# A change to a kernel

A Trainium2 kernel in raw Bass. Each change is traced through the code before it is run; then its result is given, and at the end why.

## The inputs

From the reference program:

~~~python
kernel_name = 'mk_adaln_d1_jaxref_r4_d2d41f'
~~~

The reference program's inputs, by name, type and shape:

~~~text
L0_attn_X: float32 [4, 512, 512]
L0_attn_W_in: float32 [512, 1536]
L0_attn_b_in: float32 [1536]
L0_attn_W_out: float32 [512, 512]
L0_attn_b_out: float32 [512]
L0_attn_gamma: float32 [512]
L0_attn_beta: float32 [512]
L0_ffn_W_up: float32 [512, 512]
L0_ffn_W_down: float32 [512, 512]
L0_ffn_W_gate: float32 [8, 512]
L0_ffn_W_expert: float32 [512, 512]
L0_c: float32 [4, 512]
L0_wmod: float32 [512, 3072]
~~~

## The kernel

This version passes the check below. Parts that the changes do not touch are left out, as marked.

~~~python
import concourse.bass as bass
from concourse import mybir
from contextlib import ExitStack
P = 128
B, S, D = 4, 512, 512
NT = S // P
NC = D // P
ROT = D // 4
NE = 8
NCOMP = 6
EPS = 1e-5
MIN_GATE = 0.25
IDENTITY_WEIGHT = 0.5
COL_GAMMA, COL_BETA, COL_BQ, COL_C, COL_WG = 0, NC, 2 * NC, 3 * NC, 3 * NC + NC * B
COLS = COL_WG + NC * NE
WK, WV, WQ, WO = range(4)
WUP, WEXP, WDOWN = WK, WV, WQ
W_SLOT = {WK: 0, WQ: 1, WO: 2}
X_PAIR, Y_PAIR = (2, 3), (0, 1)
Q_BANKS = ((0, 1, 4, 5),) + ((4, 5, 0, 1),) * (B - 1)
U_BANKS = (4, 5)
E_PAIRS = ((2, 3), (0, 1), (2, 3), (0, 1))
# ... lines 23 to 28 stand in the diff
    f32 = mybir.dt.float32
    f32r = mybir.dt.float32r
    ALU = mybir.AluOpType
    ACT = mybir.ActivationFunctionType
    x_rows = X.rearrange("b (t p) d -> (b t) p d", p=P)
    out_rows = out.rearrange("b (t p) d -> (b t) p d", p=P)
    x_batch = X.rearrange("b (t p) d -> b p t d", p=P)
    out_batch = out.rearrange("b (t p) d -> b p t d", p=P)
# ... lines 37 to 39 left out
    with ctx:
        def sb(name, shape, dt=f32):
            return ctx.enter_context(nc.sbuf_tensor(name, shape, dt))
        def sem(name):
            return ctx.enter_context(nc.semaphore(name))
# ... lines 45 to 66 left out
        acc = sb("acc", [P, D + 2 * ROT])
        sc0 = prod[:, 0:D].rearrange("p (k m) -> p k m", k=NC)
        rows = v_sb[0:64, 0, :]
        mod_raw, mod_abs, mod_sign, gate_rows = (xs[:, (3 * NT + i) * D:(3 * NT + i + 1) * D] for i in range(4))
        col = sb("col", [P, COLS])
        idn = sb("idn", [P, P])
        half = sb("half", [P, 2])
# ... lines 74 to 81 left out
        row_bias = xsum[0:64, 0:1]
# ... lines 83 to 86 left out
        xmv = sb("xmv", [P, NT, 2])
        xve = sb("xve", [P, NT])
        xrs = sb("xrs", [P, NT])
# ... lines 90 to 105 left out
        tex = sb("tex", [P, NT, 2])
        tsum = sb("tsum", [P, NT])
        trec = sb("trec", [P, NT])
        trw = sb("trw", [P, NT, 2])
        rsum = sb("rsum", [P, NT])
        ps = ctx.enter_context(nc.psum_tensor("ps", [P, 8, 512], f32))
        col_in = sem("col_in")
# ... lines 113 to 119 stand in the diff
        wkv_in = [[sem(f"wkv_in{k}{i}") for i in range(2)] for k in range(NC)]
        w_in = [sem(f"w_in{i}") for i in range(7)]
        row_out = sem("row_out")
        ca_in = sem("ca_in")
        ga_in = sem("ga_in")
        gb_in = [sem(f"gb_in{b}") for b in range(B)]
# ... lines 126 to 131 stand in the diff
        sign_s, gate_s = sem("sign_s"), sem("gate_s")
        modt_ps, col_sb = sem("modt_ps"), sem("col_sb")
        t0_full = sem("t0_full")
        whi_k, whi_v = sem("whi_k"), sem("whi_v")
        whi = sem("whi")
        wlo = sem("wlo")
        wlo_q = sem("wlo_q")
        wlo_k, wlo_v = sem("wlo_k"), sem("wlo_v")
        wlo_out = sem("wlo_out")
# ... lines 141 to 150 left out
        xst_s, xmv_s, xve_s, xrs_s = (sem(n) for n in ("xst_s", "xmv_s", "xve_s", "xrs_s"))
# ... lines 152 to 182 left out
        def tok(b, t):
            return slice((b * NT + t) * D, (b * NT + t + 1) * D)
# ... lines 185 to 197 left out
        def e_out(b, t, part):
            return ps[:, e_pair(b, t)[0]:e_pair(b, t)[0] + 2, part]
        E_PART, G_PART = slice(0, D // 2), slice(D // 2, HALF_E)
        def x_slot(b):
            return xs[:, b * NT * D:(b + 1) * NT * D]
# ... lines 203 to 219 left out
            return t_bank(b + 1, 0)
        def before_on_pair(b, t):
            n = b * NT + t
            while n > 0:
                n -= 1
                if set(kv_pair(n // NT, n % NT)) == set(kv_pair(b, t)):
                    return n
# ... lines 227 to 232 stand in the diff
        w_raw = (stage[:, 0, :], stage[:, 1, :], stage[:, 1, :], stage[:, 0, :], stage[:, 1, :], stage[:, 0, :], stage[:, 1, :])
        @block.sync
        def _(sp):
            sp.dma_start(col[:], cols).then_inc(col_in, 16)
# ... lines 237 to 249 stand in the diff
            sp.dma_start(x_slot(1).rearrange("p (t d) -> p t d", t=NT), x_batch[1]).then_inc(x_in, 16)
            sp.dma_start(bkv_bc[:].rearrange("p a d -> p (a d)"), brow[0:1, 0:2 * D].to_broadcast([P, 2 * D])).then_inc(const_in, 16)
            sp.dma_start(rot_sb[:], rot).then_inc(const_in, 16)
            def load_x(b):
                if b > 1:
                    sp.wait_ge(x_in, (b - 1) * 16)
                sp.dma_start(x_slot(b).rearrange("p (t d) -> p t d", t=NT), x_batch[b]).then_inc(x_in, 16)
            def load_modulation(b):
                if b > 1:
                    sp.wait_ge(h1_s, b * NT)
                sp.dma_start(ca_bc[:], mod_rows[ROW_CA, b:b + 1, :].to_broadcast([P, D])).then_inc(ca_in, 16)
                sp.dma_start(sa_bc[:], mod_rows[ROW_SA, b:b + 1, :].to_broadcast([P, D])).then_inc(ca_in, 16)
# ... lines 262 to 270 left out
            sp.wait_ge(mod_sb, 1)
            sp.dma_start(mod_rows[ROW_CA], rows[0:B, :]).then_inc(row_out, 16)
            sp.dma_start(mod_rows[ROW_SA], rows[32:32 + B, :]).then_inc(row_out, 16)
            load_component(0)
            sp.wait_ge(row_out, 32)
            load_modulation(1)
            load_component(2)
            sp.wait_ge(wlo_k, NC)
            load_component(3)
            sp.wait_ge(wlo_v, NC)
            sp.dma_start(w_raw[2], w[2]).then_inc(w_in[2], 16)
            sp.dma_start(bo_bc[:], brow[0:1, 2 * D:3 * D].to_broadcast([P, D])).then_inc(bo_in, 16)
# ... lines 283 to 288 stand in the diff
            sp.wait_ge(gate_out, 32)
            for b in range(B):
                sp.dma_start(gate_bc[:, b * D:(b + 1) * D],
# ... lines 292 to 302 stand in the diff
            sp.wait_ge(wlo, 1)
            sp.dma_start(w_raw[6], w[6]).then_inc(w_in[6], 16)
            load_gate_b(B - 1)
            for i in range((B - 1) * NT):
                sp.wait_ge(out_s, i + 1)
                sp.dma_start(out_rows[i], xs[:, i * D:(i + 1) * D]).then_inc(out_dma, 16)
            for i, (t, part, _) in enumerate(LAST_PARTS):
                sp.wait_ge(last_out, i + 1)
                sp.dma_start(out_rows[(B - 1) * NT + t][:, part], xs[:, tok(B - 1, t)][:, part]).then_inc(out_dma, 16)
            sp.wait_ge(out_dma, ((B - 1) * NT + len(LAST_PARTS)) * 16)
        @block.gpsimd
        def _(pool):
            def power(dst, src, n, s):
# ... lines 316 to 324 stand in the diff
            def shift_h0(t):
                rstd_h(0, t, 1)
                pool.wait_ge(hrs_s, t + 1)
                pool.wait_ge(nmu_s, t + 1)
                nc.gpsimd.tensor_tensor(hnm[:, t:t + 1], nmu[:, t:t + 1], hrs[:, t:t + 1], ALU.mult).then_inc(hnm_s, 1)
            def out_weight(k):
                raw = w_raw[3][:, k * D:(k + 1) * D]
                if k == 0:
                    pool.wait_ge(w_in[3], 16)
                nc.gpsimd.tensor_copy(w_hi_of(WO, k), raw).then_inc(whi_out, 1)
                pool.wait_ge(whi_out, k + 1)
                nc.gpsimd.tensor_tensor(w_lo_of(WO, k), raw, w_hi_of(WO, k).bitcast(f32), ALU.subtract).then_inc(wlo_out, 1)
# ... lines 337 to 340 left out
            def low_chunk(i, k, s):
                nc.gpsimd.tensor_tensor(w_lo_of(W_ORDER[i], k), w_raw[i][:, k * D:(k + 1) * D],
                                        w_hi_of(W_ORDER[i], k).bitcast(f32), ALU.subtract).then_inc(s, 1)
            def low_expert(k):
                pool.wait_ge(whi, EXP_HI)
                nc.gpsimd.tensor_tensor(e_cols(wv_lo, k), halves(w_raw[5][:, k * D:(k + 1) * D]),
                                        e_cols(wv_hi, k).bitcast(f32), ALU.subtract).then_inc(wlo_expert, 1)
            def low_part(i, hi_ready, counts, s):
                for k in range(NC):
                    pool.wait_ge(hi_ready, counts[k])
                    low_chunk(i, k, s)
            def low_kv(i, k):
                pool.wait_ge(whi_v if i else whi_k, k + 1)
                low_chunk(i, k, wlo_v if i else wlo_k)
            def low_q(k):
                pool.wait_ge(whi, 1)
                low_chunk(2, k, wlo_q)
            def weight(b, t):
                n = b * NT + t
                pool.wait_ge(nsq_s, n * 2 + 2)
                wait(pool, wgt_s, n - 1)
                power(rnm[:, t % 2, :], nsq[:, t % 2, :], 2, rnm_s)
                pool.wait_ge(rnm_s, n + 1)
# ... lines 364 to 366 left out
            def x2_out(b, t):
# ... lines 368 to 371 left out
                nc.gpsimd.tensor_tensor(xs[:, tok(b, t)], xs[:, tok(b, t)], h, ALU.add).then_inc(x2_pool, 1)
            def base(g, t):
                pool.wait_ge(z_s, g * NT + t + 1)
                h = h_row_of(g, t)
                nc.gpsimd.tensor_tensor(h, h, bo_bc[:], ALU.add).then_inc(base_s, 1)
# ... lines 377 to 383 left out
            def attention(b):
# ... lines 385 to 401 left out
                else:
# ... lines 403 to 405 left out
                    if b == 1:
                        pool.wait_ge(ga_in, B * 16)
# ... lines 408 to 411 left out
                        scale_rows(b + 1, 3)
                    weight(b, 1)
                    if b + 2 < B:
                        rstd_x(b + 2)
                    rstd_h(b + 1, 0, NT)
                    weight(b, 2)
                    weight(b, 3)
# ... lines 419 to 424 stand in the diff
                if b < B - 1:
                    for t in range(NT):
                        base(b + 1, t)
                else:
                    pool.wait_ge(gate_hi, 1)
# ... lines 430 to 447 stand in the diff
                attention(b)
            rstd_h(B + 1, 0, NT)
            x2_out(B - 1, 2)
            x2_out(B - 1, 3)
            low_part(6, whi, (4,) * NC, wlo_down)
            for g in range(B + 2, 2 * B):
                rstd_h(g, 0, NT)
        @block.scalar
        def _(act):
            def split_hi(i):
                act.wait_ge(w_in[i], 16)
# ... lines 459 to 462 left out
                if i == 5:
                    nc.scalar.activation(wv_hi[:].rearrange("p k (h c) -> p (k h) c", h=2)[:, :, 0:D // 2],
                                         w_raw[i].rearrange("p (k c) -> p k c", c=D // 2), ACT.Copy).then_inc(whi, 1)
                    nc.scalar.activation(gate_cols(wv_hi), gate_w, ACT.Copy).then_inc(gate_hi, 1)
                else:
                    nc.scalar.activation(w3_hi[:, W_SLOT[W_ORDER[i]]].rearrange("p k n -> p (k n)"), w_raw[i], ACT.Copy).then_inc(whi, 1)
            def norm_sums(b, t):
                n = b * NT + t
                wait(act, rnm_s, n - 1)
                k_rows, v_rows = ps[:, kv_pair(b, t)[0], :], v_sb[:, t % 2, :]
# ... lines 473 to 477 left out
            def split_hi_kv(i, k):
                act.wait_ge(wkv_in[k][i], 16)
                nc.scalar.activation(w_hi_of(W_ORDER[i], k), w_raw[i][:, k * D:(k + 1) * D],
                                     ACT.Copy).then_inc(whi_v if i else whi_k, 1)
            def t0_evac(t):
                act.wait_ge(t_ps, t + 1)
                bank = ps[:, T_BANKS[t % 2], :]
                for c in range(NC):
                    part = bank[:, c * P:(c + 1) * P]
                    nc.scalar.activation(part, part, ACT.Identity, bias=col[:, COL_BETA + c:COL_BETA + c + 1],
                                         scale=col[:, COL_GAMMA + c:COL_GAMMA + c + 1]).then_inc(t0_full, 1)
                act.wait_ge(t0_full, (t + 1) * NC)
                nc.scalar.activation(t_hi[:, 0, :, t * P:(t + 1) * P], bank.rearrange("p (c s) -> p c s", c=NC),
                                     ACT.Copy).then_inc(t_his, 1)
            def x_sums():
                act.wait_ge(x_in, (B - 1) * 16)
                for t in range(NT):
                    wait(act, xsum_s, t)
                    nc.scalar.activation(xjunk[:], xs[:, tok(B - 1, t)], ACT.Identity,
                                         accum_out=xsum[:, t:t + 1]).then_inc(xsum_s, 1)
            def x_squares():
                act.wait_ge(xmn_s, 1)
                for t in range(NT):
                    act.wait_ge(xsum_s, NT + t)
                    nc.scalar.activation(xjunk[:], xs[:, tok(B - 1, t)], ACT.Square, bias=xmn[:, t:t + 1],
                                         accum_out=xss[:, t:t + 1]).then_inc(xsum_s, 1)
            def normalise_x1(t):
                act.wait_ge(t_ps, t + 1)
                act.wait_ge(xnm_s, 1)
                nc.scalar.activation(z[:, t, :], xs[:, tok(1, t)], ACT.Identity, bias=xnm[:, t:t + 1],
                                     scale=xrs[:, t:t + 1]).then_inc(xn_s, 1)
            def normalise_x(g):
                act.wait_ge(t_ps, g * NC)
                act.wait_ge(xnm_s, g)
                for t in range(NT):
                    nc.scalar.activation(z[:, t, :], xs[:, tok(g, t)], ACT.Identity, bias=xnm[:, t:t + 1],
                                         scale=xrs[:, t:t + 1]).then_inc(xn_s, 1)
            def normalise(g, t0, n):
                act.wait_ge(hnm_s, g * NT + t0 + n)
                if t0 == 0:
                    wait(act, t_ps, g * NC)
                for t in range(t0, t0 + n):
                    src = h_row_of(g, t) if g < B else xs[:, tok(g - B, t)]
                    nc.scalar.activation(z[:, t, :], src, ACT.Identity, bias=hnm[:, t:t + 1],
                                         scale=hrs[:, t:t + 1]).then_inc(z_s, 1)
            def t_evac(g, c):
                n = g * NC + c
                act.wait_ge(t_ps, n + 1)
                whole = ps[:, t_bank(g, c), :]
                if g >= B:
                    j = (g - B) * NC + c
                    scale, bias = cb_col[:, j:j + 1], sb_col[:, j:j + 1]
                else:
                    scale, bias = col[:, COL_GAMMA + c:COL_GAMMA + c + 1], col[:, COL_BETA + c:COL_BETA + c + 1]
                nc.scalar.activation(whole, whole, ACT.Identity, bias=bias, scale=scale).then_inc(t_full, 1)
                act.wait_ge(t_full, n + 1 - NC)
                nc.scalar.activation(t_hi[:, g % 2, c, :], whole, ACT.Copy).then_inc(t_his, 1)
            def q_evac(b, c):
# ... lines 536 to 539 left out
                whole = ps[:, Q_BANKS[b][c], :]
                nc.scalar.activation(whole, whole, ACT.Identity,
                                     bias=ab_col[:, c:c + 1], scale=a_col[:, c:c + 1]).then_inc(q_full, 1)
                act.wait_ge(q_full, n + 1)
                nc.scalar.activation(g_hi[:, c, :], whole, ACT.Copy).then_inc(q_his, 1)
            def u_evac(b, c):
                act.wait_ge(u_ps, b * NC + c + 1)
                nc.scalar.activation(g_hi[:, c, :], ps[:, U_BANKS[c % 2], :], ACT.Relu).then_inc(u_his, 1)
# ... lines 548 to 555 left out
            def first_attention():
                t0_evac(3)
# ... lines 558 to 560 left out
                act.wait_ge(mod_ps, 2)
                nc.scalar.activation(mod_abs, ps[:, MOD_BANK, :], ACT.Abs, scale=2.0).then_inc(abs_s, 1)
                act.wait_ge(abs_s, 1)
                nc.scalar.activation(mod_raw, ps[:, MOD_BANK, :], ACT.Copy).then_inc(mod_row_s, 1)
                normalise(1, 0, 2)
                norm_sums(0, 2)
                normalise(1, 2, 2)
# ... lines 568 to 570 left out
            def attention(b):
# ... lines 572 to 579 left out
                if b < B - 1:
                    normalise(b + 1, 0, 2)
                norm_sums(b, 2)
                if b < B - 1:
                    normalise(b + 1, 2, 2)
                else:
                    normalise(B, 0, NT)
                norm_sums(b, 3)
                if b == B - 1:
                    split_hi(5)
                for c in range(NC):
                    t_evac(b + 1, c)
                if b + 2 < B:
                    normalise_x(b + 2)
            act.wait_ge(col_in, 16)
            nc.scalar.activation(sc_t[:, 0, :], col[:, COL_C:COL_C + NC * B], ACT.Exp, scale=-1.0).then_inc(c_exp, 1)
# ... lines 596 to 615 stand in the diff
            normalise_x1(1)
            normalise(0, 3, 1)
            normalise_x1(2)
            first_attention()
            for b in range(1, B):
                attention(b)
            def ffn(b):
                last = b == B - 1
                for t in range(2):
                    e_logits(b, t)
                    e_evac(b, t)
                    if b > 0 and not last:
                        normalise(b + B + 1, 2 * t, 2)
                e_logits(b, 2)
                e_logits(b, 3)
                if b == 0:
                    normalise(B + 1, 0, NT)
# ... lines 633 to 648 left out
        def _(dve):
            v = nc.vector
            def split_lo(i):
                dve.wait_ge(whi, 3)
                r = W_ORDER[i]
                v.tensor_tensor(w3_lo[:, W_SLOT[r]].rearrange("p k n -> p (k n)"), w_raw[i],
                                w3_hi[:, W_SLOT[r]].rearrange("p k n -> p (k n)").bitcast(f32), ALU.subtract).then_inc(wlo, 1)
# ... lines 656 to 662 left out
            def x_aggr(g):
                for t in range(NT):
                    dve.wait_ge(xst_s, g * NT + t + 1)
                    v.bn_aggr(xmv[:, t, :], xst[:, t, :]).then_inc(xmv_s, 1)
                dve.wait_ge(xmv_s, g * NT + NT)
                v.tensor_scalar(xve[:], xmv[:, :, 1], EPS, None, ALU.add).then_inc(xve_s, 1)
            def x_mean():
                dve.wait_ge(xsum_s, NT)
                v.tensor_scalar(xmn[:], xsum[:], -1.0 / D, None, ALU.mult).then_inc(xmn_s, 1)
            def x_var():
# ... lines 673 to 679 stand in the diff
                else:
                    dve.wait_ge(xmn_s, 1)
                    v.tensor_tensor(xnm[:], xmn[:], xrs[:], ALU.mult).then_inc(xnm_s, 1)
            def h_row(g, t):
                n = g * NT + t
                h = h_row_of(g, t)
                dve.wait_ge(scaled_s, n + 1 - NT)
                if t == 0:
                    dve.wait_ge(ca_in, g * 32)
                v.tensor_tensor(h, h, sa_bc[:], ALU.add).then_inc(h1_s, 1)
# ... lines 690 to 697 left out
            def h_aggr(g, t0, n):
# ... lines 699 to 702 left out
                v.tensor_scalar(hve[:, t0:t0 + n], hmv[:, t0:t0 + n, 1], EPS, None, ALU.add).then_inc(hve_s, n)
# ... lines 704 to 707 left out
            def t0_split(t):
                dve.wait_ge(t_his, t + 1)
                at = slice(t * P, (t + 1) * P)
                v.tensor_tensor(t_lo[:, 0, :, at], ps[:, T_BANKS[t % 2], :].rearrange("p (c s) -> p c s", c=NC),
                                t_hi[:, 0, :, at].bitcast(f32), ALU.subtract).then_inc(t_los, 1)
            def t_split(g, c):
                dve.wait_ge(t_his, g * NC + c + 1)
                v.tensor_tensor(t_lo[:, g % 2, c, :], ps[:, t_bank(g, c), :], t_hi[:, g % 2, c, :].bitcast(f32),
                                ALU.subtract).then_inc(t_los, 1)
            def kv_rows(b, t):
# ... lines 718 to 720 left out
                v.tensor_tensor(ps[:, k_bank, :], ps[:, k_bank, :], bkv_bc[:, 0, :], ALU.add).then_inc(kb_s, 1)
                wait(dve, nsq_s, (n - 1) * 2)
                v.tensor_tensor(v_sb[:, t % 2, :], ps[:, v_bank, :], bkv_bc[:, 1, :], ALU.add).then_inc(kv_sb, 1)
            def kv_products(b, t):
                n = b * NT + t
                k, val = ps[:, kv_pair(b, t)[0], :], v_sb[:, t % 2, :]
# ... lines 727 to 729 left out
                turned = ps[:, kv_pair(b, t)[1], :]
# ... lines 731 to 734 left out
                v.tensor_tensor(turned[:, 2 * ROT:3 * ROT], cross[:, 0:ROT], turned[:, 0:ROT], ALU.add).then_inc(krot, 1)
                dve.wait_ge(kprod, n + 1)
                v.tensor_tensor(turned[:, ROT:2 * ROT], prod[:, 0:ROT], prod[:, ROT:2 * ROT], ALU.subtract).then_inc(krot, 1)
# ... lines 738 to 740 left out
            def kv_sum(b, t):
# ... lines 742 to 744 left out
                if t == 0:
                    wait(dve, a_ps, b)
                    v.tensor_scalar(acc[:], prod[:], wgt[:, 0:1], None, ALU.mult).then_inc(kacc, 1)
                else:
                    dve.wait_ge(kacc, n)
                    v.scalar_tensor_tensor(acc[:], prod[:], wgt[:, t % 2:t % 2 + 1], acc[:],
                                           ALU.mult, ALU.add).then_inc(kacc, 1)
            def a_pairs(b):
                dve.wait_ge(kacc, b * NT + NT)
                blocks = acc[:].rearrange("p (g i r) -> p g i r", g=3, i=2)
                v.tensor_tensor(fold, blocks[:, 0:3:2, 0, :], blocks[:, 0:3:2, 1, :], ALU.add).then_inc(afold, 1)
                dve.wait_ge(afold, b * 3 + 1)
                v.tensor_tensor(pair[:, 0, :], fold[:, 0, :], fold[:, 1, :], ALU.add).then_inc(afold, 1)
                v.tensor_tensor(pair[:, 1, :], fold[:, 0, :], fold[:, 1, :], ALU.subtract).then_inc(afold, 1)
            def a_evac(b):
                dve.wait_ge(a_ps, b + 1)
                v.tensor_scalar(a_col[:], ps[:, sum_bank(b), 0:NC], 1.0 - IDENTITY_WEIGHT, IDENTITY_WEIGHT,
                                ALU.mult, ALU.add).then_inc(a_sb, 1)
                dve.wait_ge(a_sb, b + 1)
                v.tensor_tensor(ab_col[:], a_col[:], col[:, COL_BQ:COL_BQ + NC], ALU.mult).then_inc(ab_sb, 1)
            def q_split(b, c):
                dve.wait_ge(q_his, b * NC + c + 1)
                v.tensor_tensor(g_lo[:, c, :], ps[:, Q_BANKS[b][c], :], g_hi[:, c, :].bitcast(f32),
                                ALU.subtract).then_inc(q_los, 1)
            def o_evac(b, t):
# ... lines 770 to 773 left out
                v.tensor_tensor(h, ps[:, Q_BANKS[b][t], :], h, ALU.add).then_inc(o_y, 1)
            def x2_out(b, t):
# ... lines 776 to 779 left out
                v.tensor_tensor(xs[:, tok(b, t)], xs[:, tok(b, t)], h, ALU.add).then_inc(x2_dve, 1)
# ... lines 781 to 787 left out
            def first_attention():
# ... lines 789 to 794 left out
                t0_split(2)
                kv_products(0, 0)
                kv_sum(0, 0)
                h_row(1, 0)
                kv_rows(0, 1)
                h_row(1, 1)
                t0_split(3)
                h_stats(1, 0)
                h_stats(1, 1)
                h_aggr(1, 0, 2)
                kv_products(0, 1)
# ... lines 806 to 812 stand in the diff
                h_stats(1, 3)
                h_aggr(1, 2, 2)
                mod_cols()
                kv_rows(0, 3)
                h_shift(1, 2, 2)
                kv_products(0, 2)
                kv_sum(0, 2)
                kv_products(0, 3)
                t_split(1, 0)
                kv_sum(0, 3)
                t_split(1, 1)
                a_pairs(0)
                t_split(1, 2)
# ... lines 826 to 831 stand in the diff
                        x_row_stats(2, c)
                if b == 1:
                    x_aggr(2)
                kv_rows(b, 0)
# ... lines 836 to 848 stand in the diff
                    h_aggr(B, 0, NT)
                kv_rows(b, 1)
                if b == 1:
# ... lines 852 to 857 stand in the diff
                    h_row(b + 1, 3)
                    h_stats(b + 1, 2)
                    h_stats(b + 1, 3)
                    h_aggr(b + 1, 0, NT)
                else:
                    h_shift(B, 0, NT)
                kv_sum(b, 1)
# ... lines 865 to 879 left out
            v.memset(half[:, 0:1], 1.0).then_inc(cst, 1)
            v.memset(half[:, 1:2], 0.5).then_inc(cst, 1)
# ... lines 882 to 886 left out
            v.tensor_scalar(sc_t[:, 1, :], sc_t[:, 0, :], 1.0, None, ALU.add).then_inc(c_steps, 1)
            dve.wait_ge(c_steps, 1)
            v.reciprocal(sc_t[:, 2, :], sc_t[:, 1, :]).then_inc(c_steps, 1)
            dve.wait_ge(c_steps, 2)
            first = col[:, COL_C:COL_C + NC * B].rearrange("p (k b) -> p k b", k=NC)[:, :, 0:1]
            v.tensor_tensor(sc0, sc_t[:, 2, :].rearrange("p (k b) -> p k b", k=NC)[:, :, 0:1].to_broadcast([P, NC, P]),
                            first.to_broadcast([P, NC, P]), ALU.mult).then_inc(c_steps, 1)
# ... lines 894 to 907 stand in the diff
                v.scalar_tensor_tensor(h_row_of(0, t), xs[:, tok(0, t)], xmv[:, t, 0:1], ps[:, 2, :],
                                       ALU.subtract, ALU.mult).then_inc(scaled0_s, 1)
            def h_aggr0(t):
# ... lines 911 to 917 stand in the diff
                h = h_row_of(0, t)
# ... lines 919 to 930 stand in the diff
                dve.wait_ge(modt_ps, 1)
                turned = ps[:, MODT_BANK, :].rearrange("p (c j b) -> p j b c", c=NC, j=4)
                v.tensor_scalar(cb_col[:].rearrange("p (b c) -> p b c", c=NC), turned[:, 2, 0:B, :], 1.0, None,
# ... lines 934 to 964 stand in the diff
                for t in range(NT):
                    dve.wait_ge(lg_s, b * NT + t + 1)
                    v.max(top8[:, t, :], lg[:, t, :]).then_inc(top_s, 1)
                dve.wait_ge(top_s, b * 5 + 4)
                v.tensor_tensor(tdif[:], top8[:, :, 0:2], top8[:, :, 0:1].to_broadcast([P, NT, 2]),
                                ALU.subtract).then_inc(top_s, 1)
            def routing_sum(b):
                dve.wait_ge(ex_s, b + 1)
                v.tensor_tensor(tsum[:], tex[:, :, 0], tex[:, :, 1], ALU.add).then_inc(lg_sum, 1)
# ... lines 974 to 979 left out
                v.tensor_tensor(rsum[:], trw[:, :, 0], trw[:, :, 1], ALU.add).then_inc(rsum_s, 1)
            def u_split(b, c):
                dve.wait_ge(u_his, b * NC + c + 1)
                v.scalar_tensor_tensor(g_lo[:, c, :], ps[:, U_BANKS[c % 2], :], 0.0, g_hi[:, c, :].bitcast(f32),
                                       ALU.max, ALU.subtract).then_inc(u_los, 1)
# ... lines 985 to 989 left out
            def add_experts(t):
# ... lines 991 to 994 left out
                v.tensor_tensor(x, x, y, ALU.add).then_inc(eg_s, 1)
            def d_evac_last(i):
# ... lines 997 to 999 left out
                v.tensor_tensor(y, ps[:, bank, part], gate_bc[:, (B - 1) * D:][:, part], ALU.mult).then_inc(d_y, 1)
                dve.wait_ge(d_y, (B - 1) * NT * 2 + i + 1)
                dve.wait_ge(eg_s, 2 * t + 2)
                v.tensor_tensor(x, x, y, ALU.add).then_inc(last_out, 1)
            def d_evac(b, t):
# ... lines 1005 to 1007 left out
                v.scalar_tensor_tensor(halves(y), expert(b, t), rsum[:, t:t + 1], halves(ps[:, D_BANKS[t % 2], :]),
                                       ALU.mult, ALU.add).then_inc(d_y, 1)
# ... lines 1010 to 1012 left out
                v.tensor_tensor(xs[:, tok(b, t)], xs[:, tok(b, t)], y, ALU.add).then_inc(out_s, 1)
# ... lines 1014 to 1045 left out
            finish_rows(B - 1)
            h_shift(B + 1, 0, NT)
            for b in range(B):
                ffn(b)
        @block.tensor
        def _(pe):
            mm = nc.tensor.matmul
            def three(dst, l_hi, l_lo, r_hi, r_lo, start, stop):
# ... lines 1054 to 1059 stand in the diff
                    last = mm(ps[:, bank, :], sc0[:, k, :], src[:, k * D:(k + 1) * D], start=(k == 0), stop=(k == NC - 1))
                last.then_inc(bc_ps, 1)
            def mod_pair(ks):
                for k in ks:
                    for j, src in enumerate((x_slot(2), x_slot(3))):
                        last = mm(ps[32 * j:32 * j + 32, ROW_BANK, :], sc[:, k * B:k * B + 32],
                                  src[:, k * D:(k + 1) * D], start=(k == 0), stop=(k == NC - 1),
                                  tile_position=(0, 32 * j))
                if ks[-1] == NC - 1:
                    last.then_inc(mod_ps, 1)
            def mod_rest():
                for comp, _ in MODS:
# ... lines 1072 to 1074 left out
                for k in range(NC):
                    for j in range(4):
                        last = mm(ps[32 * j:32 * j + 32, MOD_BANK, :], sc[:, k * B:k * B + 32],
                                  MODS[j][1][:, k * D:(k + 1) * D], start=(k == 0), stop=(k == NC - 1),
                                  tile_position=(0, 32 * j))
                last.then_inc(mod_ps, 1)
            def mod_turn():
                pe.wait_ge(mod_row_s, 1)
                for c in range(NC):
                    last = nc.tensor.transpose(ps[:, MODT_BANK, c * P:(c + 1) * P], mod_raw[:, c * P:(c + 1) * P], idn[:])
                last.then_inc(modt_ps, 1)
            def transposes0(t):
                pe.wait_ge(z_s, t + 1)
                wait(pe, t_los, t - 1)
                for c in range(NC):
                    last = nc.tensor.transpose(ps[:, T_BANKS[t % 2], c * P:(c + 1) * P], z[:, t, c * P:(c + 1) * P], idn[:])
                last.then_inc(t_ps, 1)
            def transposes(g, c):
# ... lines 1093 to 1101 left out
                for t in range(NT):
                    last = nc.tensor.transpose(ps[:, t_bank(g, c), t * P:(t + 1) * P], z[:, t, c * P:(c + 1) * P], idn[:])
                last.then_inc(t_ps, 1)
            def kv_tile(b, t):
                prior = before_on_pair(b, t)
                if prior is not None:
                    pe.wait_ge(kv_sb, prior + 1)
                    pe.wait_ge(krot, prior * 3 + 3)
                if b > 0 and t == 2:
                    pe.wait_ge(o_y, (b - 1) * NT + NT)
                if b == 0 and t == 2:
# ... lines 1113 to 1120 stand in the diff
                        pe.wait_ge(t_los, t + 1)
                    if b > 0 and t == 0:
                        pe.wait_ge(t_los, b * NC + max(k + 1, 2))
                    lo, hi = t_lo[:, b % 2, k, t * P:(t + 1) * P], t_hi[:, b % 2, k, t * P:(t + 1) * P]
                    for bank, r, split in zip(banks, (WK, WV), (wlo_k, wlo_v)):
                        if b > 0 and t == 0 and k == 0 and r == WV:
                            pe.wait_ge(a_sb, b)
                        if t == 0:
                            pe.wait_ge(split, k + 1)
                        last = three(ps[:, bank, :], hi, lo, w_hi_of(r, k), w_lo_of(r, k), k == 0, k == NC - 1)
                last.then_inc(kv_ps, 1)
            def feature_chunk(g, bank, r, c, s):
                for k in range(NC):
                    if r == WQ and g == 0 and c == 0:
                        pe.wait_ge(wlo_q, k + 1)
                    last = three(ps[:, bank, :], w_hi_of(r, k)[:, c * P:(c + 1) * P], w_lo_of(r, k)[:, c * P:(c + 1) * P],
                                 t_hi[:, g % 2, k, :], t_lo[:, g % 2, k, :], k == 0, k == NC - 1)
                last.then_inc(s, 1)
            def a_sums(b):
                pe.wait_ge(afold, b * 3 + 3)
                pe.wait_ge(t_los, (b + 1) * NC + (1 if b < B - 1 else 3))
                a = ps[:, sum_bank(b), :]
                mm(a[:, 0:1], pair[:, 0, :], half[:, 1:2], start=True, stop=True)
                mm(a[:, 1:2], pair[:, 1, :], half[:, 1:2], start=True, stop=True)
                mm(a[:, 2:3], acc[:, 2 * P:3 * P], half[:, 0:1], start=True, stop=True)
                mm(a[:, 3:4], acc[:, 3 * P:4 * P], half[:, 0:1], start=True, stop=True).then_inc(a_ps, 1)
            def out_rows_of(b):
                for t in range(NT):
                    for k in range(NC):
                        if t == 0:
                            pe.wait_ge(q_los, b * NC + k + 1)
                            pe.wait_ge(wlo_out, k + 1)
                        done = three(ps[:, Q_BANKS[b][t], :], g_hi[:, k, t * P:(t + 1) * P], g_lo[:, k, t * P:(t + 1) * P],
                                     w_hi_of(WO, k), w_lo_of(WO, k), k == 0, k == NC - 1)
                    done.then_inc(o_ps, 1)
            def attention(b):
                kv_tile(b, 0)
                if b > 0:
                    out_rows_of(b - 1)
                for t in range(1, NT):
                    if b == 0 and t == 1:
                        pe.wait_ge(h1_s, NT)
                    kv_tile(b, t)
                    if b == 0 and t == 2:
                        mod_rest()
# ... lines 1166 to 1173 stand in the diff
                        wait(pe, o_y, (b - 1) * NT + (NT if b == 1 else c + 1))
                    else:
                        pe.wait_ge(kv_sb, b * NT + 3)
                        pe.wait_ge(krot, (b * NT + 3) * 3)
                    feature_chunk(b, Q_BANKS[b][c], WQ, c, q_ps)
                    if c == 1:
                        transposes(b + 1, 0)
                        transposes(b + 1, 1)
                    if c == 2:
# ... lines 1183 to 1196 stand in the diff
                if t >= 2:
                    pe.wait_ge(lg_s, b * NT + t - 1)
                    pe.wait_ge(es_s, b * NT + t - 1)
                elif b > 0:
                    pe.wait_ge(es_s, (b - 1) * NT + t + 3)
                for k in range(NC):
                    if t == 0:
# ... lines 1204 to 1208 left out
                    for h, bank in enumerate(e_pair(b, t)):
                        at = slice(h * HALF_E, (h + 1) * HALF_E)
                        done = three(ps[:, bank, 0:HALF_E], t_h, t_l, wv_hi[:, k, at], wv_lo[:, k, at], k == 0, k == NC - 1)
                done.then_inc(e_ps, 1)
            def ffn(b):
# ... lines 1214 to 1235 left out
                whole = [(t, slice(0, D), D_BANKS[t % 2]) for t in range(NT)]
                for i, (t, part, bank) in enumerate(LAST_PARTS if last else whole):
# ... lines 1238 to 1244 left out
                    for k in range(NC):
                        if i == 0 and k == NC - 1:
                            pe.wait_ge(u_los, b * NC + NC)
                        done = three(ps[:, bank, part], g_hi[:, k, t * P:(t + 1) * P], g_lo[:, k, t * P:(t + 1) * P],
# ... lines 1249 to 1255 left out
def layout(inputs):
# ... lines 1257 to 1262 left out
    w_in = a["L0_attn_W_in"].reshape(D, 3, D)[:, :, perm]
    b_in = a["L0_attn_b_in"].reshape(3, D)[:, perm]
    w = [w_in[:, 1], w_in[:, 2], w_in[:, 0], a["L0_attn_W_out"][perm, :],
# ... lines 1266 to 1294 left out
~~~

## The check

Each version is built for the chip and then run in the instruction-level simulator with its race detector on. The run must end, and the outputs must be finite and agree with the reference within bounds. A version can fail by a data race, a semaphore race, a deadlock, NaN or inf, wrong values, a read of memory that it has not written, or a refusal by the build. The simulator fills memory that was never written with NaN and refuses most reads of bytes that still belong to an earlier tile. The race detector takes semaphore waits and drains, with what follows from them, as order. Queue order serves between TensorE's matmuls and transposes, except in the row-tile case below; on another engine it does not order a compute instruction's write after an earlier compute instruction's read, whatever the distance. It also counts as data races, when nothing orders them, two engines on one PSUM bank and 32-partition quadrant, reads included; two matmuls from different row tiles of one tiling mode into one bank and quadrant; and two Pool instructions in which different Q7 cores both read or both write the same 16 partitions, the cores being counted from each operand's start partition. A wait on an engine's compute instruction covers its earlier compute instructions. Most reads of SBUF or PSUM bytes last written under another tensor's name are refused, padding included.

## Change 1, to the kernel above

~~~diff
--- before.py
+++ after.py
@@ -23,6 +23,7 @@
 ROW_BANK, MOD_BANK, MODT_BANK = 4, 0, 1
 D_BANKS = (4, 5)
 T_BANKS = (6, 7)
+IDLE_BANK = 7
 FIRST_PAIRS = (Y_PAIR, X_PAIR, (4, 5))
 HALF_E = D // 2 + NE // 2
 def build(nc, X, cols, ident, rot, w, wmod, brow, out):
@@ -113,7 +114,7 @@
         const_in = sem("const_in")
         bo_in = sem("bo_in")
         x_in = sem("x_in")
-        x0_in = [sem(f"x0_in{i}") for i in range(2)]
+        x0_in = [sem(f"x0_in{i}") for i in range(3)]
         wm_in = [sem(f"wm_in{i}") for i in range(NCOMP)]
         ca_w = [sem(f"ca_w{k}") for k in range(NC)]
         sa_w = [sem(f"sa_w{k}") for k in range(NC)]
@@ -126,6 +127,7 @@
         cst = sem("cst")
         c_exp = sem("c_exp")
         c_steps = sem("c_steps")
+        idle_s = sem("idle_s")
         mod_ps = sem("mod_ps")
         mod_sb = sem("mod_sb")
         mod_row_s = sem("mod_row_s")
@@ -227,6 +229,7 @@
             return None
         HALF = D // 2
         LAST_PARTS = [(0, slice(0, D), 4), (1, slice(0, D), 5), (2, slice(0, D), 6), (3, slice(0, HALF), 7), (3, slice(HALF, D), 4)]
+        X0_PARTS = (slice(0, 1), slice(1, 2), slice(2, NT))
         W_ORDER = (WK, WV, WQ, WO, WUP, WEXP, WDOWN)
         EXP_HI = 2
         MODS = ((2, x_slot(2)), (5, gate_bc[:]), (4, x_slot(3)), (3, stage[:, 0, :]))
@@ -237,13 +240,15 @@
             for k in range(NC):
                 sp.dma_start(x_slot(2)[:, k * D:(k + 1) * D], wmod[1][:, k * D:(k + 1) * D]).then_inc(ca_w[k], 16)
             def load_x0(i):
-                sp.dma_start(x_slot(0)[:, 2 * i * D:2 * (i + 1) * D].rearrange("p (t d) -> p t d", t=2),
-                             x_batch[0][:, 2 * i:2 * i + 2, :]).then_inc(x0_in[i], 16)
+                rows0 = X0_PARTS[i]
+                sp.dma_start(x_slot(0).rearrange("p (t d) -> p t d", t=NT)[:, rows0, :],
+                             x_batch[0][:, rows0, :]).then_inc(x0_in[i], 16)
             load_x0(0)
             for k in range(NC):
                 sp.dma_start(x_slot(3)[:, k * D:(k + 1) * D], wmod[0][:, k * D:(k + 1) * D]).then_inc(sa_w[k], 16)
             load_x0(1)
             sp.dma_start(idn[:], ident).then_inc(ident_in, 16)
+            load_x0(2)
             for k in range(NC):
                 for i in range(2):
                     sp.dma_start(w_raw[i][:, k * D:(k + 1) * D], w[i][:, k * D:(k + 1) * D]).then_inc(wkv_in[k][i], 16)
@@ -283,6 +288,11 @@
             sp.wait_ge(mod_ps, 2)
             load_x(2)
             sp.dma_start(w_raw[3], w[3]).then_inc(w_in[3], 16)
+            sp.wait_ge(wlo_q, NC)
+            sp.dma_start(w_raw[4], w[4]).then_inc(w_in[4], 16)
+            load_modulation(2)
+            sp.wait_ge(wlo_out, NC)
+            sp.dma_start(w_raw[5], w[5]).then_inc(w_in[5], 16)
             sp.wait_ge(gate_s, 1)
             sp.dma_start(mod_rows[ROW_GA], gate_rows[0:B, :]).then_inc(gate_out, 16)
             sp.dma_start(mod_rows[ROW_GB], gate_rows[32:32 + B, :]).then_inc(gate_out, 16)
@@ -292,11 +302,6 @@
                              mod_rows[ROW_GA, b:b + 1, :].to_broadcast([P, D])).then_inc(ga_in, 16)
             sp.wait_ge(modt_ps, 1)
             load_x(3)
-            sp.wait_ge(wlo_q, NC)
-            sp.dma_start(w_raw[4], w[4]).then_inc(w_in[4], 16)
-            sp.wait_ge(wlo_out, NC)
-            sp.dma_start(w_raw[5], w[5]).then_inc(w_in[5], 16)
-            load_modulation(2)
             load_modulation(3)
             for b in range(B - 1):
                 load_gate_b(b)
@@ -316,9 +321,10 @@
                 nc.gpsimd.tensor_tensor(dst, src, expo[:, 0:n], ALU.pow).then_inc(s, 1)
             def rstd_x0(i):
                 pool.wait_ge(xve_s, i + 1)
-                power(xrs[:, 2 * i:2 * i + 2], xve[:, 2 * i:2 * i + 2], 2, xrs_s)
+                rows0 = X0_PARTS[i]
+                power(xrs[:, rows0], xve[:, rows0], rows0.stop - rows0.start, xrs_s)
             def rstd_x(g):
-                pool.wait_ge(xve_s, g + 2)
+                pool.wait_ge(xve_s, g + 3)
                 if g == 1:
                     pool.wait_ge(h1_s, NT)
                 power(xrs[:], xve[:], NT, xrs_s)
@@ -419,6 +425,7 @@
                 pool.wait_ge(afold, b * 3 + 3)
                 if b == 0:
                     pool.wait_ge(bo_in, 16)
+                    pool.wait_ge(gate_s, 1)
                     for t in range(NT):
                         base(0, t)
                     rstd_x(2)
@@ -430,18 +437,21 @@
                     nc.gpsimd.tensor_tensor(gate_cols(wv_lo), gate_w, gate_cols(wv_hi).bitcast(f32), ALU.subtract).then_inc(gate_lo, 1)
                     for k in range(NC):
                         low_expert(k)
+            nc.gpsimd.memset(acc[:, 0:2 * P], 0.0).then_inc(idle_s, 1)
             pool.wait_ge(cst, 3)
             rstd_x0(0)
+            rstd_x0(1)
+            shift_h0(0)
             low_kv(0, 0)
-            shift_h0(0)
-            rstd_x0(1)
             low_kv(1, 0)
             shift_h0(1)
+            rstd_x0(2)
             low_kv(0, 1)
+            low_kv(1, 1)
+            low_kv(1, 2)
+            low_kv(0, 3)
+            low_kv(1, 3)
             shift_h0(2)
-            low_kv(1, 1)
-            low_kv(0, 2)
-            low_kv(0, 3)
             rstd_x(1)
             shift_h0(3)
             for b in range(B):
@@ -596,20 +606,20 @@
             act.wait_ge(cst, 5)
             act.wait_ge(bc_ps, 1)
             nc.scalar.activation(ps[:, 2, :], ps[:, 2, :], ACT.Identity, bias=half[:, 0:1], scale=half[:, 0:1]).then_inc(ca1_s, 1)
-            for k in range(2):
+            split_hi_kv(0, 0)
+            normalise(0, 0, 1)
+            split_hi_kv(1, 0)
+            t0_evac(0)
+            split_hi_kv(0, 1)
+            normalise(0, 1, 1)
+            split_hi_kv(1, 1)
+            act.wait_ge(mod_ps, 1)
+            nc.scalar.activation(rows, ps[0:64, ROW_BANK, :], ACT.Identity, bias=row_bias, scale=half[0:64, 0:1]).then_inc(mod_sb, 1)
+            for k in range(2, NC):
                 split_hi_kv(0, k)
                 split_hi_kv(1, k)
-            split_hi_kv(0, 2)
-            normalise(0, 0, 1)
-            split_hi_kv(1, 2)
-            split_hi_kv(0, 3)
-            t0_evac(0)
-            normalise(0, 1, 1)
-            split_hi_kv(1, 3)
-            act.wait_ge(mod_ps, 1)
-            nc.scalar.activation(rows, ps[0:64, ROW_BANK, :], ACT.Identity, bias=row_bias, scale=half[0:64, 0:1]).then_inc(mod_sb, 1)
+            t0_evac(1)
             normalise(0, 2, 1)
-            t0_evac(1)
             t0_evac(2)
             norm_sums(0, 0)
             normalise_x1(0)
@@ -673,7 +683,7 @@
                 dve.wait_ge(xsum_s, 2 * NT)
                 v.tensor_scalar(xve[:], xss[:], 1.0 / D, EPS, ALU.mult, ALU.add).then_inc(xve_s, 1)
             def x_shift(g):
-                dve.wait_ge(xrs_s, g + 2)
+                dve.wait_ge(xrs_s, g + 3)
                 wait(dve, xn_s, (g - 1) * NT)
                 if g < B - 1:
                     v.scalar_tensor_tensor(xnm[:], xmv[:, :, 0], -1.0, xrs[:], ALU.mult, ALU.mult).then_inc(xnm_s, 1)
@@ -806,7 +816,6 @@
                 h_shift(1, 0, 2)
                 kv_rows(0, 2)
                 kv_sum(0, 1)
-                mod_gates()
                 h_row(1, 2)
                 h_row(1, 3)
                 h_stats(1, 2)
@@ -826,6 +835,8 @@
                 t_split(1, 3)
             def attention(b):
                 a_evac(b - 1)
+                if b == 1:
+                    mod_gates()
                 for c in range(NC):
                     q_split(b - 1, c)
                     if b == 1:
@@ -836,13 +847,14 @@
                 kv_products(b, 0)
                 if b == 1:
                     x_shift(2)
+                if b == 1:
+                    dve.wait_ge(ga_in, B * 16)
                 finish_rows(b - 1)
                 if b == 1:
                     x_mean()
                 kv_sum(b, 0)
                 if b < B - 1:
                     h_row(b + 1, 0)
-                    h_row(b + 1, 1)
                 else:
                     for t in range(NT):
                         x2_rows(B, t)
@@ -852,6 +864,7 @@
                     x_var()
                 kv_products(b, 1)
                 if b < B - 1:
+                    h_row(b + 1, 1)
                     h_stats(b + 1, 0)
                     h_stats(b + 1, 1)
                     h_row(b + 1, 2)
@@ -894,14 +907,14 @@
             v.tensor_tensor(sc[:, 0:NC * B], sc_t[:, 2, :], col[:, COL_C:COL_C + NC * B], ALU.mult).then_inc(c_steps, 1)
             def x0_stats(i):
                 dve.wait_ge(x0_in[i], 16)
-                for t in (2 * i, 2 * i + 1):
+                rows0 = X0_PARTS[i]
+                for t in range(rows0.start, rows0.stop):
                     v.bn_stats(xst[:, t, :], xs[:, tok(0, t)]).then_inc(xst_s, 1)
-            def x0_aggr(i):
-                for t in (2 * i, 2 * i + 1):
+                for t in range(rows0.start, rows0.stop):
                     dve.wait_ge(xst_s, t + 1)
                     v.bn_aggr(xmv[:, t, :], xst[:, t, :]).then_inc(xmv_s, 1)
-                dve.wait_ge(xmv_s, 2 * i + 2)
-                v.tensor_scalar(xve[:, 2 * i:2 * i + 2], xmv[:, 2 * i:2 * i + 2, 1], EPS, None, ALU.add).then_inc(xve_s, 1)
+                dve.wait_ge(xmv_s, rows0.stop)
+                v.tensor_scalar(xve[:, rows0], xmv[:, rows0, 1], EPS, None, ALU.add).then_inc(xve_s, 1)
             def scale_row0(t):
                 if t == 0:
                     dve.wait_ge(ca1_s, 1)
@@ -911,7 +924,7 @@
                 h_aggr(0, t, 1)
                 v.tensor_scalar(nmu[:, t:t + 1], hmv[:, t, 0:1], -1.0, None, ALU.mult).then_inc(nmu_s, 1)
             def h_row0(t):
-                dve.wait_ge(xrs_s, t // 2 + 1)
+                dve.wait_ge(xrs_s, min(t, 2) + 1)
                 if t == 0:
                     dve.wait_ge(bc_ps, 2)
                 dve.wait_ge(scaled0_s, t + 1)
@@ -919,12 +932,11 @@
                 v.scalar_tensor_tensor(h, h, xrs[:, t:t + 1], ps[:, 3, :], ALU.mult, ALU.add).then_inc(h1_s, 1)
             def split_lo_kv(i, k):
                 dve.wait_ge(whi_v if i else whi_k, k + 1)
-                dve.wait_ge(wlo_v if i else wlo_k, k)
                 v.tensor_tensor(w_lo_of(W_ORDER[i], k), w_raw[i][:, k * D:(k + 1) * D],
                                 w_hi_of(W_ORDER[i], k).bitcast(f32), ALU.subtract).then_inc(wlo_v if i else wlo_k, 1)
             def mod_gates():
                 dve.wait_ge(mod_row_s, 1)
-                v.tensor_scalar(mod_sign, ps[:, MOD_BANK, :], 0.0, 0.5, ALU.is_ge, ALU.subtract).then_inc(sign_s, 1)
+                v.tensor_scalar(mod_sign, mod_raw, 0.0, 0.5, ALU.is_ge, ALU.subtract).then_inc(sign_s, 1)
                 dve.wait_ge(sign_s, 1)
                 v.scalar_tensor_tensor(gate_rows, mod_abs, 2 * MIN_GATE, mod_sign, ALU.max, ALU.mult).then_inc(gate_s, 1)
             def mod_cols():
@@ -934,31 +946,28 @@
                                 ALU.add).then_inc(col_sb, 1)
                 v.tensor_copy(sb_col[:].rearrange("p (b c) -> p b c", c=NC), turned[:, 3, 0:B, :]).then_inc(col_sb, 1)
             x0_stats(0)
-            x0_aggr(0)
             scale_row0(0)
-            scale_row0(1)
             x0_stats(1)
             h_row0(0)
             h_stats(0, 0)
             h_aggr0(0)
-            x0_aggr(1)
+            scale_row0(1)
             h_row0(1)
             h_stats(0, 1)
             h_aggr0(1)
+            x0_stats(2)
+            t0_split(0)
             scale_row0(2)
             h_row0(2)
             h_stats(0, 2)
             h_aggr0(2)
-            t0_split(0)
+            split_lo_kv(0, 2)
             scale_row0(3)
             h_row0(3)
-            split_lo_kv(1, 2)
-            split_lo_kv(1, 3)
             t0_split(1)
             x_stats(1)
             x_aggr(1)
             first_attention()
-            dve.wait_ge(ga_in, B * 16)
             for b in range(1, B):
                 attention(b)
             def routing(b):
@@ -1054,6 +1063,9 @@
                 mm(dst, l_hi, r_hi, start=start, stop=False)
                 mm(dst, l_hi, r_lo, start=False, stop=False)
                 return mm(dst, l_lo, r_hi, start=False, stop=stop)
+            def idle_products(n):
+                for _ in range(n):
+                    mm(ps[:, IDLE_BANK, 0:2 * P], acc[:, 0:P], acc[:, 0:2 * P], start=True, stop=True)
             def mod_first(bank, src, sems):
                 for k in range(NC):
                     pe.wait_ge(sems[k], 16)
@@ -1113,8 +1125,8 @@
                     pe.wait_ge(mod_sb, 1)
                 banks = kv_pair(b, t)
                 for k in range(NC):
-                    if b == 0 and t == 0 and k == 1:
-                        transposes0(2)
+                    if b == 0 and t < 2 and k == 1:
+                        transposes0(t + 1)
                     if b == 0 and t == 2 and k == 2:
                         transposes0(3)
                     if b == 0 and k == 0:
@@ -1166,8 +1178,6 @@
                     if b == 0 and t == 3:
                         mod_turn()
                 for c in range(NC):
-                    if b == 0 and c == 0:
-                        pe.wait_ge(sign_s, 1)
                     if b == 0 and c == 1:
                         pe.wait_ge(col_sb, 2)
                     if c < 2:
@@ -1183,14 +1193,16 @@
                         transposes(b + 1, 2)
                         transposes(b + 1, 3)
                 a_sums(b)
+            pe.wait_ge(idle_s, 1)
+            idle_products(5)
             pe.wait_ge(c_steps, 4)
             mod_first(2, x_slot(2), ca_w)
             mod_first(3, x_slot(3), sa_w)
-            mod_pair((0, 1))
+            mod_pair((0, 1, 2))
             pe.wait_ge(ident_in, 16)
             transposes0(0)
-            mod_pair((2, 3))
-            transposes0(1)
+            mod_pair((3,))
+            idle_products(4)
             for b in range(B):
                 attention(b)
             def expert_rows(b, t):
~~~

### Trace

1. Hunks in order:
- `IDLE_BANK = 7`, one of `T_BANKS`; `x0_in` grows to 3; new semaphore `idle_s`; `X0_PARTS` is tiles 0, 1 and 2..3.
- Sync: `load_x0` follows `X0_PARTS`; loads of `w[4]`, modulation 2 and `w[5]` move ahead of the `gate_s` wait.
- Pool: `rstd_x0`/`rstd_x` counts; new `gate_s` wait before `base(0,t)`; `memset` of `acc[:, 0:256]`; the start order of `low_kv`, `shift_h0` and `rstd_x0`.
- Scalar: start order of `split_hi_kv`, `normalise` and `t0_evac`.
- Vector: `x_shift` count; `mod_gates` moves into `attention(1)` and reads `mod_raw`; the `ga_in` wait moves; `h_row(b+1,1)` moves; `x0_stats` absorbs `x0_aggr`; `split_lo_kv` loses a wait; the calls become `split_lo_kv(0,2)` alone.
- Tensor: `idle_products`; `transposes0(1)` moves into `kv_tile(0,0)`; the `sign_s` wait goes; `mod_pair` is divided 3+1.

2. First X batch. Parts cover tiles {0}, {1}, {2,3}. `x0_stats(0..2)` waits `x0_in[i]` 16, then the `bn_aggr` waits use `xst_s` t+1, and `xmv_s` is awaited at `rows0.stop` = 1, 2, 4. `xve_s` therefore ends at 3. `rstd_x0(i)` needs 1, 2, 3. `rstd_x(1)` needs 1+3 = 4, given by `x_aggr(1)`; `rstd_x(2)` needs 5, and batch 3 needs 6 from `x_var`. `xrs_s` counts the same way, and `x_shift(g)` asks g+3. `h_row0(t)` asks `min(t, 2) + 1` = 1, 2, 3, 3, which matches. Does `x_aggr(1)` overwrite `xve` under Pool's read? No: `h_row0(3)` waited `xrs_s` 3 first.

3. Idle products. Operands are fp32 SBUF slices of `acc`, 128 stationary columns and 256 moving, output 256 fp32 in bank 7: legal for one bank. Who writes `acc[:, 0:256]` first? Pool's `memset`, then `pe.wait_ge(idle_s, 1)`. Vector's `kv_sum(0,0)` later overwrites `acc`; it consumes products of `kv_tile(0,0)`, whose `kv_ps` increment is on TensorE after both idle batches. The PSUM side: the second batch, in bank 7, precedes `transposes0(1)` in the same queue, and `t0_evac(0)` works in bank 6. Nothing reads the idle result. This closes.

4. Gates. Does dropping `sign_s` expose bank 0 to `feature_chunk(0, 0, ...)`? Vector now reads `mod_raw` in SBUF, so only Scalar's two reads of `MOD_BANK` remain. `mod_turn` waits `mod_row_s` 1, set by the second of them after `abs_s`, and `mod_turn` precedes the chunk. Bank 1 still has `col_sb` 2. Later, `load_x(3)` overwrites `mod_raw`, `mod_abs` and `mod_sign`; sync has passed `gate_s` 1 and `modt_ps` 1 by then. This closes.

5. Possible deadlock round `gate_s`. Pool now waits `gate_s` in `attention(0)`. It comes from Vector after `a_evac(0)`, which needs `a_ps` 1, from `a_sums(0)`, which needs `afold` 3 and `t_los` 5; Vector gives both in `first_attention` (`a_pairs(0)`, `t_split(1,0)`). No printed step of that chain needs Pool past its wait. `rstd_x(2)` behind it feeds `x_shift(2)`, which follows `mod_gates` on Vector. Sync now waits `wlo_out` 4 before the `ga_in` loads; the call of `out_weight` is in lines left out, so its place against Pool's own `ga_in` wait cannot be fixed from the printed lines. PE's need of `wlo_out` in `out_rows_of(0)` is early, and nothing printed shows a cycle.

6. Moved loads. `w[4]` goes to stage half 1 after `wlo_q` 4, which ends the reads of `w_raw[2]` (`low_q` itself waits `whi`). `w[5]` goes to half 0 after `wlo_out` 4. `load_modulation(2)` waits `h1_s` 8: four `h_row0` and four `h_row(1,·)`, the last of them reached in `first_attention`. Vector's `ga_in` wait still stands before `finish_rows(0)`. These close.

7. Low parts of the K and V weights. Pool now does (0,0), (1,0), (0,1), (1,1), (1,2), (0,3), (1,3); Vector does `split_lo_kv(0, 2)`. Totals: `wlo_v` 4, all from Pool; `wlo_k` 3 from Pool plus 1 from Vector. The totals are right. Is the sequence on `wlo_k` fixed? TensorE relies on it: `pe.wait_ge(split, k + 1)` for k = 0..3 takes count k+1 to mean that chunks 0..k are done.

8. The removed line `dve.wait_ge(wlo_v if i else wlo_k, k)` held Vector's increment behind k earlier ones. What else could order Vector's chunk 2 after Pool's chunk 1?
- Vector's last relevant wait is `h_row0(2)`: `xrs_s` 3, from `rstd_x0(2)`. On Pool that comes after `low_kv(0, 0)`, `low_kv(1, 0)` and `shift_h0(1)`, but before `low_kv(0, 1)`. So chunk 0 is covered, chunk 1 is not.
- `whi_k` 3 comes from Scalar's `split_hi_kv(0, 2)`. Ahead of it are `normalise(0, 1, 1)`, needing `hnm_s` 2 from `shift_h0(1)`, and `mod_ps` 1, from `mod_pair((3,))`. Neither follows `low_kv(0, 1)`.
- `t0_split(0)` needs `t_his` 1, from `t0_evac(0)`: no tie either.

9. The consequence at TensorE. With chunk 0 done, `wlo_k` = 1. Either Pool's (0,1) or Vector's (0,2) may make it 2. In `kv_tile(0,0)` at k = 1, `transposes0(1)` asks `z_s` 2, which Scalar reaches without chunk 1. Then `wlo_k` ≥ 2 can be met by Vector's chunk 2, and `three(...)` for WK reads `w_lo_of(WK, 1)`, which Pool may still be writing. The `wlo_v` 2 wait, which would cover Pool's (0,1), comes only with `r` = WV, after the WK products.

10. Another instance at k = 2: count 3 may be chunks 0, 1, 3 from Pool, because `low_kv(0, 3)` waits only `whi_k` 4 and never Vector's chunk. Then `w_lo_of(WK, 2)` is unguarded as well. So two engines' increments on one semaphore are mutually unordered, at waits that distinguish them.

11. Remaining places: `transposes0(2)` in `kv_tile(0,1)` waits `t_los` 1 before reusing bank 6, and `transposes0(3)` waits `t_los` 2 before bank 7. Scalar's `t0_evac(1)` needs `t_ps` 2, given after k = 0 of the first tile, whose needs (`t_los` 1, chunk 0 of both weights) are met earlier. `h_row(b+1,1)` only moves later, before its `h_stats`. No fault there.

12. Weighing: the unordered increments of `wlo_k` exist on every schedule as a missing order. Their effect is first met at the `wlo_k` ≥ 2 wait of `kv_tile(0,0)`. The unprotected read of the weight follows from that wait, so a data race is the second name for the same fault; the hidden place of `out_weight` is a lesser doubt. The forecast is a semaphore race on `wlo_k`.

Verdict before the run: it fails with a semaphore race (chance of passing: 5 in 100).

### Result

The version failed with a semaphore race.

~~~text
SemaphoreRace: DVE (I-1105) increments semaphore 160:wlo_k from 2 to 3 and is not ordered after PE (I-2154)'s wait for it >= 2, which can be met by Pool (I-189) (incremented it to 2) and also by this update: on hardware the wait may pass after either.
~~~

## Trying a fix

Steps 8 to 10 found this: I-1105 is Vector's `split_lo_kv(0, 2)`, I-189 Pool's `low_kv(0, 1)`, I-2154 TensorE's `wlo_k` ≥ 2 wait. A repair must chain chunk 2 behind Pool's chunk 1 and Pool's chunk 3 behind chunk 2, keeping the new division.

~~~diff
--- before.py
+++ after.py
@@ -450,4 +450,5 @@
             low_kv(1, 1)
             low_kv(1, 2)
+            pool.wait_ge(wlo_k, 3)
             low_kv(0, 3)
             low_kv(1, 3)
@@ -933,4 +934,5 @@
             def split_lo_kv(i, k):
                 dve.wait_ge(whi_v if i else whi_k, k + 1)
+                dve.wait_ge(wlo_v if i else wlo_k, k)
                 v.tensor_tensor(w_lo_of(W_ORDER[i], k), w_raw[i][:, k * D:(k + 1) * D],
                                 w_hi_of(W_ORDER[i], k).bitcast(f32), ALU.subtract).then_inc(wlo_v if i else wlo_k, 1)
~~~

Vector's increment now follows `wlo_k` 2 and Pool's last one follows `wlo_k` 3, so every count names its chunks. The new risk is a deadlock: chunk 2 needs `whi_k` 3, `xrs_s` 3, `t_his` 1 and Pool's (0, 1), none of which needs Pool past `low_kv(1, 2)`. The printed waits form no cycle. A fault hidden behind this one, perhaps around `gate_s` and the left-out `out_weight` calls, is the main doubt. Chance of passing: 82 in 100.

The patched version passed the check.

The pass confirms that the two waits together close the race on `wlo_k` and that no deadlock or second fault stood behind it in the simulator; neither was run alone, and the patched version was not run on a chip. They cure the fault and keep the new division of chunks. The chain is not the only possible repair, as "must chain" would have it: a semaphore of its own for Vector's chunk, with its own wait on TensorE before the product that reads it and on Sync before `load_component(3)`, and with the counts awaited on `wlo_k` lowered to match, would also satisfy the rule, but it was not tried. Given up is some freedom of order: Vector's chunk 2 waits for Pool's `low_kv(0, 1)`, and Pool's `low_kv(0, 3)`, `low_kv(1, 3)` and `shift_h0(2)` wait for chunk 2.

## Why change 1 failed

The rule, for increments of 1 as on `wlo_k` here and a wait that its engine does not already know to be met: an increment that a wait for at least a count did not count is safe only when it is ordered after that wait, or after the increments that the wait counted. Before the change Pool alone raised `wlo_k`, and Vector's two chunks on `wlo_v` were held by the line that the change removed.

A chip could be harmed: the architecture page of the Trainium skill says that engines synchronise only through semaphores, so the product could read `w_lo_of(WK, 1)` before Pool has written it.

The trace in hindsight. Step 8 decided it, with step 9 carrying it to the wait for 2. Step 10's second instance, `low_kv(0, 3)`, stands in the code and the patch treats it, though the run reported only the first pair. Step 12's data race is the same fault's effect. Step 5 rested partly on the left-out call of `out_weight`; the pass of the patched version, which keeps that order of loads and waits, settles that doubt for the simulator.

To carry over. When chunks counted on one semaphore are divided between two engines, check, for every wait, that each increment which it does not count is ordered after that wait or after the increments that it counts, and treat a removed wait on that same semaphore as the likely holder of that order.
